# A change to a kernel

A Trainium2 kernel in Tile for eight cores. Each change is traced through the code before it is run; then its result is given, and at the end why.

## The inputs

From the reference program:

~~~python
kernel_name = 'mk_adaln_d2_jaxref_r8_f1f854'
~~~

The reference program's inputs, by name, type and shape, before any split over the cores:

~~~text
L0_attn_hidden_states: bfloat16 [2, 512, 512]
L0_attn_wq: bfloat16 [512, 512]
L0_attn_bq: bfloat16 [512]
L0_attn_wk: bfloat16 [512, 512]
L0_attn_bk: bfloat16 [512]
L0_attn_wv: bfloat16 [512, 512]
L0_attn_bv: bfloat16 [512]
L0_attn_wl: bfloat16 [512, 512]
L0_attn_bl: bfloat16 [512]
L0_ffn_base_w: bfloat16 [512, 512]
L0_ffn_base_b: bfloat16 [512]
L0_ffn_A: bfloat16 [64, 512]
L0_ffn_B: bfloat16 [16, 512, 64]
L0_ffn_router_w: bfloat16 [16, 512]
L0_c: bfloat16 [2, 512]
L0_wmod: bfloat16 [512, 3072]
L1_attn_w_qa: bfloat16 [512, 192]
L1_attn_g_qa: bfloat16 [192]
L1_attn_w_qb: bfloat16 [192, 6144]
L1_attn_w_kva: bfloat16 [512, 128]
L1_attn_g_kva: bfloat16 [64]
L1_attn_w_kvb: bfloat16 [64, 8192]
L1_attn_w_o: bfloat16 [4096, 512]
L1_ffn_W: bfloat16 [512, 512]
L1_ffn_lora_A: bfloat16 [32, 512]
L1_ffn_lora_B: bfloat16 [512, 32]
L1_ffn_magnitude: bfloat16 [512]
L1_c: bfloat16 [2, 512]
L1_wmod: bfloat16 [512, 3072]
~~~

## The kernel

This version passes the check below. Parts that the changes do not touch are left out, as marked.

~~~python
import numpy as np
import concourse.bass as bass
from concourse import mybir
BF = mybir.dt.bfloat16
F32 = mybir.dt.float32
ACT = mybir.ActivationFunctionType
ALU = mybir.AluOpType
AX = mybir.AxisListType.X
ALL8 = ("core_a", "core_b", "hbm")
def input_shard_spec():
    return {
        "L0_attn_hidden_states": ("core_a", ("core_b", "hbm"), None),
        "L0_wmod": (None, ALL8),
        "L1_wmod": (None, ALL8),
        "L0_attn_wq": (ALL8, None),
        "L0_attn_wk": (ALL8, None),
# ... lines 17 to 37 left out
        out[r, :, 0:64] = c
        out[r, :, 64:128] = s
        out[r, 0:64, 128:256] = c.T
        out[r, 64:128, 128:256] = c.T
        out[r, 0:64, 256:384] = s.T
        out[r, 64:128, 256:384] = s.T
    return out
def _consts():
    sele = np.zeros((16, 8, 128), np.float32)
    for i in range(8):
        for e2 in range(2):
            sele[2 * i + e2, i, 64 * e2 : 64 * e2 + 64] = 1.0
    return sele.reshape(16, 1024)
def kernel(tc, ins, outs):
    nc = tc.nc
    out = outs[0]
    from contextlib import ExitStack
    with ExitStack() as ctx:
        sb = ctx.enter_context(tc.sbuf_pool(name="sb", bufs=1))
        wk2 = ctx.enter_context(tc.sbuf_pool(name="wk2", bufs=2))
        wk4 = ctx.enter_context(tc.sbuf_pool(name="wk4", bufs=4))
        wk8 = ctx.enter_context(tc.sbuf_pool(name="wk8", bufs=8))
        pp = ctx.enter_context(tc.psum_pool(name="pp", bufs=1))
        TAGS = {
            "ln0xn": "lnxn", "ln1xn": "lnxn", "ln2xn": "lnxn", "ln3xn": "lnxn",
            "h0hf": "hf", "h1hf": "hf", "h0hi": "hi", "h1hi": "hi", "h2hi": "hi", "h3hi": "hi",
            "h0lo": "lo", "h1lo": "lo", "x4": "lo", "dg00": "dgA", "dg10": "dgA", "dg01": "dgB", "dg11": "dgB",
            "row00": "rowA", "row10": "rowA", "row01": "rowB", "row11": "rowB",
            "sS": "qz", "t4": "hf", "pT": "kz", "x2": "qT", "x3": "kT", "vz": "vz", "ctx_t": "vz", "cx": "vT",
            "kbd": "big", "L1W": "big", "wqk": "wqk", "effw": "wqk", "wvb": "wvb", "wsq": "wvb",
        }
        def T(shape, dt, name):
            return sb.tile(shape, dt, name=name, tag=TAGS.get(name, name))
        PB = {"A": 3, "B": 2, "O": 1, "T": 1, "Z": 1}
# ... lines 72 to 97 stand in the diff
        wm = [T([128, 4, 384], BF, f"wm{l}") for l in range(2)]
# ... lines 99 to 110 stand in the diff
        for i, n in enumerate(["L0_attn_bq", "L0_attn_bk", "L0_attn_bv", "L0_ffn_base_b"]):
            sp(out=brow[i : i + 1, :], in_=ins[n][:].rearrange("(o n) -> o n", o=1))
        idf = T([128, 128], F32, "idf")
        idb = T([128, 128], BF, "idb")
        zz = T([128, 512], BF, "zz")
        nhalf = T([128, 1], F32, "nhalf")
        phalf = T([128, 1], F32, "phalf")
        qz = T([128, 32, 32], F32, "qz")
        kz = T([128, 32, 32], F32, "kz")
        kbd = T([128, 4, 1024], F32, "kbd")
        vbd = T([128, 4, 17, 32], F32, "vbd")
        warm = T([128, 1], F32, "warm")
        nc.gpsimd.memset(idf[:], 0.0)
        nc.gpsimd.affine_select(out=idf[:], in_=idf[:], compare_op=ALU.not_equal, fill=1.0, base=0, pattern=[[-1, 128]], channel_multiplier=1)
        nc.vector.memset(zz[:], 0.0)
        nc.vector.tensor_copy(out=idb[:], in_=idf[:])
        nc.vector.memset(nhalf[:], -0.5)
        nc.vector.memset(phalf[:], 0.5)
        nc.scalar.activation(out=warm[:], in_=phalf[:], func=ACT.Exp)
# ... lines 130 to 136 stand in the diff
        cst_d = nc.inline_tensor(_consts(), name="cst_tab")
        cst = T([16, 1024], BF, "cst")
        def dummy(n):
# ... lines 140 to 152 stand in the diff
        for a in range(4):
# ... lines 154 to 160 stand in the diff
        nc.vector.tensor_tensor(out=csf[:], in0=psc[:, 0:16], in1=ce[:], op=ALU.mult)
        cshl = T([128, 2, 2, 4, 2], BF, "cshl")
        csv = csf[:].rearrange("p (a l b) -> p l a b", a=4, l=2)
        vcopy(out=cshl[:, :, 0, :, :], in_=csv)
        nc.vector.tensor_tensor(out=cshl[:, :, 1, :, :], in0=csv, in1=cshl[:, :, 0, :, :], op=ALU.subtract)
        def layernorm_a(xin, name, dt):
            st = T([128, 6], F32, name + "st")
            nc.vector.bn_stats(out=st[:], in_=xin[:])
            mv = T([128, 2], F32, name + "mv")
            nc.vector.bn_aggr(out=mv[:], in_=st[:])
            rs = T([128, 1], F32, name + "rs")
            nc.vector.tensor_scalar_add(rs[:], mv[:, 1:2], 1e-5)
            nc.gpsimd.tensor_tensor(out=rs[:], in0=rs[:], in1=nhalf[:], op=ALU.pow)
            return xin, mv, rs, name, dt
        def layernorm_b(t):
            xin, mv, rs, name, dt = t
            xn = T([128, 512], dt, name + "xn")
            nc.vector.tensor_scalar(out=xn[:], in0=xin[:], scalar1=mv[:, 0:1], scalar2=rs[:, 0:1], op0=ALU.subtract, op1=ALU.mult)
            return xn
        def layernorm(xin, name, dt):
            return layernorm_b(layernorm_a(xin, name, dt))
        def mod_send(l):
            sm = T([128, 6], F32, f"s_mod{l}")
            ps = P("A")
            for j in range(3):
                for a in range(4):
                    for n in range(2):
                        nc.tensor.matmul(
                            ps[:, 2 * j : 2 * j + 2],
                            lhsT=wm[l][:, a, 128 * j : 128 * j + 128],
                            rhs=cshl[:, l, n, a, :],
                            start=(a == 0 and n == 0),
                            stop=(a == 3 and n == 1),
                        )
# ... lines 195 to 205 stand in the diff
        vcopy(out=wB[0:1, 0, 0:6], in_=s_mod0[0:1, :])
        sp(out=wB[:], in_=ins["L0_ffn_B"][:, :, :].rearrange("e o r -> o e r"))
        wAR = T([80, 512], BF, "wAR")
        sp(out=wAR[0:64, :], in_=ins["L0_ffn_A"][:, :])
        sp(out=wAR[64:80, :], in_=ins["L0_ffn_router_w"][:, :])
        sp(out=wqb0[:], in_=ins["L1_attn_w_qb"][0:128, :])
        sp(out=wqb1[:], in_=ins["L1_attn_w_qb"][128:192, :])
        wkvb = T([64, 4, 256], BF, "wkvb")
        sp(out=wkvb[:], in_=ins["L1_attn_w_kvb"][:, :].rearrange("r (h d) -> r h d", h=4))
        wo = T([128, 4, 512], BF, "wo")
        sp(out=wo[:], in_=ins["L1_attn_w_o"][:, :].rearrange("(h p) n -> p h n", p=128))
        sp(out=wm[1][:], in_=ins["L1_wmod"][:, :].rearrange("(a p) n -> p a n", p=128))
        wW = T([64, 512], BF, "wW")
        sp(out=wW[:], in_=ins["L1_ffn_W"][:, :])
        lA = T([32, 512], BF, "lA")
        sp(out=lA[:], in_=ins["L1_ffn_lora_A"][:, :])
        lB = T([64, 32], BF, "lB")
        sp(out=lB[:], in_=ins["L1_ffn_lora_B"][:, :])
        magb = T([64, 1], BF, "magb")
        sp(out=magb[:], in_=ins["L1_ffn_magnitude"][:].rearrange("(p o) -> p o", o=1))
        wlat = T([128, 4, 320], BF, "wlat")
        sp(out=wlat[:, :, 0:128], in_=ins["L1_attn_w_kva"][:, :].rearrange("(a p) n -> p a n", p=128))
        sp(out=wlat[:, :, 128:320], in_=ins["L1_attn_w_qa"][:, :].rearrange("(a p) n -> p a n", p=128))
        gqb = T([128, 2], BF, "gqb")
        gq_d = ins["L1_attn_g_qa"][:].rearrange("(p o) -> p o", o=1)
        sp(out=gqb[:, 0:1], in_=gq_d[0:128, :])
        sp(out=gqb[0:64, 1:2], in_=gq_d[128:192, :])
        sp(out=gqb[64:128, 1:2], in_=gq_d[128:192, :])
# ... lines 234 to 242 stand in the diff
        nc.gpsimd.dma_start(out=rope[:], in_=rope_d[bass.ds(pid_g, 1), :, :].rearrange("a p n -> (a p) n"))
        nc.gpsimd.dma_start(out=cst[:], in_=cst_d[:, :])
        dummy(4)
        def mod_recv(l):
            m = T([128, 24], F32, f"m{l}")
            src = r_mod[l][:].rearrange("p r (j b) -> p (r j) b", j=3)
            vcopy(out=m[:].rearrange("p (k o) -> p k o", o=1), in_=src[:, :, bass.ds(bsel, 1)])
            mv = m[:].rearrange("p (h v a) -> p h v a", h=2, v=3)
            nc.vector.tensor_scalar_add(mv[:, :, 1, :], mv[:, :, 1, :], 1.0)
            return m
        def mod_gates(l, m):
            mv = m[:].rearrange("p (h v a) -> p h v a", h=2, v=3)
            g = T([128, 2, 4], F32, f"g{l}")
            sg = T([128, 2, 4], F32, f"sg{l}")
            ghl = T([128, 2, 2, 4], BF, f"ghl{l}")
            nc.vector.tensor_scalar(out=sg[:], in0=mv[:, :, 2, :], scalar1=0.0, scalar2=2.0, op0=ALU.is_ge, op1=ALU.mult)
            nc.vector.scalar_tensor_tensor(out=g[:], in0=mv[:, :, 2, :], scalar=-1.0, in1=mv[:, :, 2, :], op0=ALU.mult, op1=ALU.max)
            nc.vector.tensor_scalar_max(g[:], g[:], 0.25)
            nc.vector.scalar_tensor_tensor(out=g[:], in0=sg[:], scalar=-1.0, in1=g[:], op0=ALU.add, op1=ALU.mult)
            vcopy(out=ghl[:, 0, :, :], in_=g[:])
            nc.vector.tensor_tensor(out=ghl[:, 1, :, :], in0=g[:], in1=ghl[:, 0, :, :], op=ALU.subtract)
            return ghl
        def mod_rows(l, ghl):
            rows = []
            for h in range(2):
                ps = P("A")
                for a in range(4):
                    for n in range(2):
                        nc.tensor.matmul(
                            ps[:, 128 * a : 128 * a + 128],
                            lhsT=ghl[:, n, h, a : a + 1].to_broadcast([128, 128]),
                            rhs=idb[:],
                            start=(n == 0),
                            stop=(n == 1),
                        )
                row = T([128, 512], F32, f"row{l}{h}")
                acopy(out=row[:], in_=ps[:])
                rows.append(row)
            return rows
        def transpose_mod(xn, m, half, name, split, dum=0):
            pss = [P("A", F32 if split else BF) for _ in range(2)]
            hi = T([128, 512], BF, name + "hi")
            lo = T([128, 512], BF, name + "lo") if split else None
            hf = T([128, 512], F32, name + "hf") if split else hi
            for a in (0, 2, 1, 3):
                nc.tensor.transpose(pss[a // 2][:, 128 * (a % 2) : 128 * (a % 2) + 128], xn[:, 128 * a : 128 * a + 128], idf[:] if split else idb[:])
            if dum:
                dummy(dum)
            for a in (0, 2, 1, 3):
                s = slice(128 * a, 128 * a + 128)
                o = 12 * half + a
                i_ = pss[a // 2][:, 128 * (a % 2) : 128 * (a % 2) + 128]
                if a < 2:
                    nc.vector.tensor_scalar(out=hf[:, s], in0=i_, scalar1=m[:, o + 4 : o + 5], scalar2=m[:, o : o + 1], op0=ALU.mult, op1=ALU.add)
                else:
                    nc.scalar.activation(out=hf[:, s], in_=i_, func=ACT.Identity, scale=m[:, o + 4 : o + 5], bias=m[:, o : o + 1])
            if split:
                for s, e_ in ((slice(0, 256), vcopy), (slice(256, 512), acopy)):
                    e_(out=hi[:, s], in_=hf[:, s])
                    nc.vector.tensor_tensor(out=lo[:, s], in0=hf[:, s], in1=hi[:, s], op=ALU.subtract)
            return hi, lo
        m0 = mod_recv(0)
        hT, hTl = transpose_mod(xn0, m0, 0, "h0", True, 4)
        hTp = T([128, 512], BF, "hTp")
        hTlp = T([128, 512], BF, "hTlp")
        for a in range(4):
            s = slice(128 * a, 128 * a + 128)
            for d_, s_ in ((hTp, hT), (hTlp, hTl)):
                gcopy(out=d_[:, s].rearrange("p (c g j) -> p c g j", c=4, g=8), in_=s_[:, s].rearrange("p (j g c) -> p c g j", j=4, g=8))
# ... lines 312 to 324 stand in the diff
        nc.vector.transpose(out=kT[:], in_=kz[:].rearrange("p h d -> p (h d)"))
        psq = qkv(0, False)
        nc.scalar.mul(qz[:, :, 0:16], psq[:].rearrange("p (h d) -> p h d", h=32), 0.25)
        for j in range(4):
            s = slice(32 * j, 32 * j + 32)
            (vcopy, acopy, gcopy, vcopy)[j](out=kbd[s, j, :], in_=kT[s, :])
        s_q = T([128, 1152], BF, "s_q")
        wv0 = wqb0[:].rearrange("p (h n) -> p h n", h=4)
        wv1 = wqb1[:].rearrange("p (h n) -> p h n", h=4)
        q0 = s_q[:, 256:768].rearrange("p (k h n) -> p k h n", k=2, h=4)
        gcopy(out=q0[:, 0, :, :], in_=wv0[:, :, 128:192])
        gcopy(out=q0[:, 1, :, 0:32], in_=wv0[:, :, 160:192])
        gcopy(out=q0[:, 1, :, 32:64], in_=wv0[:, :, 128:160])
        for pr in range(2):
            q1 = s_q[64 * pr : 64 * pr + 64, 896:1152].rearrange("p (k h n) -> p k h n", k=2, h=2)
            w = wv1[:, 2 * pr : 2 * pr + 2, :]
            gcopy(out=q1[:, 0, :, :], in_=w[:, :, 128:192])
            gcopy(out=q1[:, 1, :, 0:32], in_=w[:, :, 160:192])
            gcopy(out=q1[:, 1, :, 32:64], in_=w[:, :, 128:160])
        qT = T([128, 1024], F32, "qT")
        nc.vector.transpose(out=qT[:], in_=qz[:].rearrange("p h d -> p (h d)"))
        psv = qkv(2, True)
        vz = T([128, 16, 32], F32, "vz")
# ... lines 348 to 353 stand in the diff
        qTv = qT[:].rearrange("p (h n) -> p n h", h=32)
        kbv = kbd[:].rearrange("p j (t n) -> p n j t", t=32)
        for hf_ in range(2):
            ps = P("A")
            for g in range(4):
                for c in range(4):
                    n = (hf_ * 4 + g) * 4 + c
                    nc.tensor.matmul(
                        ps[32 * c : 32 * c + 32, 128 * g : 128 * g + 128],
                        lhsT=qTv[:, n, :],
                        rhs=kbv[:, n, :, :],
                        start=True,
                        stop=True,
                        tile_position=(0, 32 * c),
                    )
            s = slice(512 * hf_, 512 * hf_ + 512)
            mx = nmx[:, 16 * hf_ : 16 * hf_ + 16]
            psv3 = ps[:].rearrange("p (g t) -> p g t", t=32)
            nc.vector.reduce_max(out=mx, in_=psv3, axis=AX)
            nc.vector.tensor_tensor(
# ... lines 374 to 382 stand in the diff
        for i in range(8):
            nc.tensor.transpose(ps[:, 64 * i : 64 * i + 64], wB[:, 2 * i : 2 * i + 2, :].rearrange("p e r -> p (e r)"), idb[0:64, 0:64])
        acopy(out=s_B[:].rearrange("p a n -> p (a n)"), in_=ps[:, 0:512])
        bcast(r_B, s_B)
        for hf_ in range(2):
            s = slice(512 * hf_, 512 * hf_ + 512)
            nc.vector.transpose(out=pT[:, s], in_=sS[:, s])
        pTv = pT[:].rearrange("p (g j h) -> p g j h", g=8, j=4)
        cx = T([128, 16, 32], F32, "cx")
        rec = T([128, 32], F32, "rec")
        vbv = vbd[:].rearrange("p c d n -> p n c d")
        for hf_ in range(2):
            ps = P("A")
            for g in range(4):
                for j in range(4):
                    nc.tensor.matmul(
                        ps[32 * j : 32 * j + 32, 68 * g : 68 * g + 68],
                        lhsT=pTv[:, hf_ * 4 + g, j, :],
                        rhs=vbv[:, (hf_ * 4 + g) * 4 + j, :, :],
                        start=True,
                        stop=True,
                        tile_position=(0, 32 * j),
                    )
            pv = ps[:, 0:272].rearrange("p (n d) -> p n d", d=17)
            rc = rec[:, 16 * hf_ : 16 * hf_ + 16]
            nc.vector.reciprocal(rc.unsqueeze(2), pv[:, :, 16:17])
            nc.vector.tensor_tensor(
                out=cx[:, :, 16 * hf_ : 16 * hf_ + 16].rearrange("p d n -> p n d"),
                in0=pv[:, :, 0:16],
                in1=rc.unsqueeze(2).to_broadcast([128, 16, 16]),
                op=ALU.mult,
            )
        ctx_t = T([128, 512], F32, "ctx_t")
        nc.vector.transpose(out=ctx_t[:].rearrange("p (h d) -> p d h", d=16), in_=cx[:])
        x1 = T([128, 512], F32, "x1")
        nc.vector.tensor_tensor(out=ctx_t[:], in0=ctx_t[:], in1=ga0[:], op=ALU.mult)
        nc.vector.tensor_tensor(out=x1[:], in0=ctx_t[:], in1=x0[:], op=ALU.add)
        ART = T([128, 4, 144], BF, "ART")
        ps = P("B", BF)
        for a in range(4):
            nc.tensor.transpose(ps[:, 80 * a : 80 * a + 80], wAR[:, 128 * a : 128 * a + 128], idb[0:80, 0:80])
        pv = ps[:, 0:320].rearrange("p (a n) -> p a n", a=4)
        acopy(out=ART[:, :, 0:64], in_=pv[:, :, 0:64])
        acopy(out=ART[:, :, 64:144], in_=pv[:, :, 0:80])
# ... lines 427 to 430 left out
        for hp in range(2):
            ps = P("B", BF)
            for h2 in range(2):
                h = 2 * hp + h2
                o = 320 * h2
                nc.tensor.transpose(ps[:, o : o + 128], wqb0[:, 192 * h : 192 * h + 128], idb[:])
                nc.tensor.transpose(ps[:, o + 128 : o + 192], wqb1[:, 192 * h : 192 * h + 128], idb[0:64, 0:64])
                nc.tensor.transpose(ps[:, o + 192 : o + 256], wkvb[:, h, 0:128], idb[0:64, 0:64])
                nc.tensor.transpose(ps[:, o + 256 : o + 320], wkvb[:, h, 128:256], idb[0:64, 0:64])
            pv = ps[:, 0:640].rearrange("p (h n) -> p h n", h=2)
            acopy(out=wT1[:, 2 * hp : 2 * hp + 2, :], in_=pv[:, :, 0:192])
            acopy(out=wkT[:, 2 * hp : 2 * hp + 2, :], in_=pv[:, :, 192:256])
            acopy(out=wvT[:, 2 * hp : 2 * hp + 2, :], in_=pv[:, :, 256:320])
        ps = P("B")
        for h in range(4):
            nc.tensor.matmul(ps[:, 64 * h : 64 * h + 64], lhsT=wT1[:, h, 0:128], rhs=wkT[:, h, :], start=True, stop=True)
        acopy(out=s_q[:, 0:256], in_=ps[:, 0:256])
        ps = P("B")
        for h in range(4):
            pr = h // 2
            nc.tensor.matmul(
                ps[64 * pr : 64 * pr + 64, 64 * (h % 2) : 64 * (h % 2) + 64],
                lhsT=wT1[:, h, 128:192],
                rhs=wkT[:, h, :],
                start=True,
                stop=True,
                tile_position=(0, 64 * pr),
            )
        acopy(out=s_q[:, 768:896], in_=ps[:, 0:128])
        bcast(r_q, s_q)
        s_o = T([128, 2, 512], BF, "s_o")
        for pr in range(2):
            ps = P("B")
            for h2 in range(2):
                h = 2 * pr + h2
                nc.tensor.matmul(ps[64 * h2 : 64 * h2 + 64, :], lhsT=wvT[:, h, :], rhs=wo[:, h, :], start=True, stop=True, tile_position=(0, 64 * h2))
# ... lines 467 to 488 stand in the diff
            nc.tensor.matmul(psl[:, 0:16], lhsT=h1[:, 128 * a : 128 * a + 128], rhs=ART[:, a, 128:144], start=(a == 0), stop=False)
        for a in range(4):
            nc.tensor.matmul(psr[:, 0:128], lhsT=ART[:, a, 0:128], rhs=h1[:, 128 * a : 128 * a + 128], start=(a == 0), stop=(a == 3))
        for a in range(4):
            nc.tensor.matmul(psl[:, 0:16], lhsT=h1l[:, 128 * a : 128 * a + 128], rhs=ART[:, a, 128:144], start=False, stop=(a == 3))
        resT = T([128, 128], BF, "resT")
        acopy(out=resT[:], in_=psr[:, 0:128])
# ... lines 496 to 508 stand in the diff
        nc.vector.max(out=mx8[:], in_=lg[:])
        nm1 = T([128, 1], F32, "nm1")
        nc.vector.tensor_scalar_mul(nm1[:], mx8[:, 0:1], -1.0)
        le = T([128, 16], F32, "le")
        lsum = T([128, 1], F32, "lsum")
        nc.scalar.activation(out=le[:], in_=lg[:], func=ACT.Exp, bias=nm1[:, 0:1], accum_out=lsum[:])
        em = T([128, 16], F32, "em")
        nc.vector.scalar_tensor_tensor(out=em[:], in0=lg[:], scalar=mx8[:, 1:2], in1=le[:], op0=ALU.is_ge, op1=ALU.mult)
        den = T([128, 1], F32, "den")
        nc.vector.reduce_sum(out=den[:], in_=em[:], axis=AX)
        nc.vector.scalar_tensor_tensor(out=den[:], in0=lsum[:], scalar=1e-6, in1=den[:], op0=ALU.mult, op1=ALU.add)
# ... lines 520 to 526 stand in the diff
        nc.tensor.transpose(pst[0:16, 0:128], comb[:], idb[:])
        combT = T([16, 128], BF, "combT")
        vcopy(out=combT[:], in_=pst[0:16, 0:128])
        zT = T([128, 8, 128], BF, "zT")
        sele = cst[:].rearrange("p (i n) -> p i n", i=8)
        for hf_ in range(2):
            ps = P("A")
            for i in range(4):
                nc.tensor.matmul(ps[:, 128 * i : 128 * i + 128], lhsT=sele[:, 4 * hf_ + i, :], rhs=combT[:], start=True, stop=True)
            nc.vector.tensor_tensor(
                out=zT[:, 4 * hf_ : 4 * hf_ + 4, :],
                in0=ps[:].rearrange("p (i n) -> p i n", i=4),
                in1=resT[:].unsqueeze(1).to_broadcast([128, 4, 128]),
                op=ALU.mult,
            )
        for i in range(8):
            nc.tensor.matmul(psf[:], lhsT=zT[:, i, :], rhs=r_B[:, :, i, :], start=False, stop=(i == 7))
        x2 = T([128, 512], F32, "x2")
        nc.vector.tensor_tensor(out=x2[:], in0=psf[:], in1=gb0[:], op=ALU.mult)
        nc.vector.tensor_tensor(out=x2[:], in0=x2[:], in1=x1[:], op=ALU.add)
# ... lines 547 to 562 stand in the diff
            nc.scalar.activation(out=sq[:], in_=ps[:, 0:n], func=ACT.Square, accum_out=ss[:])
            nc.gpsimd.tensor_tensor(out=ss[:], in0=ss[:], in1=phalf[:], op=ALU.pow)
            return ss
# ... lines 566 to 573 stand in the diff
        kr2 = T([128, 64], F32, "kr2")
# ... lines 575 to 644 stand in the diff
            nm = wk8.tile([128, 1], F32, name="nm")
            nc.vector.tensor_reduce(out=nm[:], in_=ps[:], axis=AX, op=ALU.max, negate=True)
            S_[h] = ps
            nm_[h] = nm
        def st_e(h):
            p = wk4.tile([128, 512], BF, name="pn")
            nc.scalar.activation(out=p[:], in_=S_[h][:], func=ACT.Exp, bias=nm_[h][:, 0:1])
            Pn[h] = p
        def st_t(h):
            if h % 2 == 0:
                ptp[h // 2] = P("B", BF)
            pt = ptp[h // 2]
            for kt in range(4):
                o = 512 * (h % 2) + 128 * kt
                nc.tensor.transpose(pt[:, o : o + 128], Pn[h][:, 128 * kt : 128 * kt + 128], idb[:])
        def st_ev(p):
            t = wk4.tile([128, 8, 128], BF, name="PT")
            (vcopy, acopy)[p % 2](out=t[:].rearrange("p a n -> p (a n)"), in_=ptp[p][:])
            PT[p] = t
        def st_pv(p):
            g = p // 2
            if p % 2 == 0:
                pos[g] = P("O")
            for h2 in range(2):
                o = 65 * (2 * (p % 2) + h2)
                for kt in range(4):
                    nc.tensor.matmul(pos[g][:, o : o + 65], lhsT=PT[p][:, 4 * h2 + kt, :], rhs=kvo[:, kt, 128:193], start=(kt == 0), stop=(kt == 3))
        def st_norm(g):
            pov = pos[g][:, 0:260].rearrange("p (h d) -> p h d", d=65)
            orc = wk2.tile([128, 4], F32, name="orc")
            nc.vector.reciprocal(orc[:].unsqueeze(2), pov[:, :, 64:65])
            on = wk2.tile([128, 4, 64], BF, name="on")
            nc.vector.tensor_tensor(out=on[:], in0=pov[:, :, 0:64], in1=orc[:].unsqueeze(2).to_broadcast([128, 4, 64]), op=ALU.mult)
            ons[g] = on
        def st_ot(g):
# ... lines 680 to 693 stand in the diff
            if 0 <= h < NH:
                st_t(h)
                if h % 2 == 1:
# ... lines 697 to 714 stand in the diff
        xn3 = layernorm(x3, "ln3", BF)
# ... lines 716 to 722 stand in the diff
            s = slice(256 * hf_, 256 * hf_ + 256)
            for a in range(4):
                nc.tensor.matmul(ps[:, 0:256], lhsT=h3T[:, 128 * a : 128 * a + 128], rhs=r_W[:, 4 * hf_ : 4 * hf_ + 4, a, :], start=(a == 0), stop=(a == 3))
            nc.vector.tensor_tensor(out=t4[:, s], in0=ps[:, 0:256], in1=gb1[:, s], op=ALU.mult)
            nc.vector.tensor_tensor(out=x4[:, s], in0=t4[:, s], in1=x3[:, s], op=ALU.add)
# ... lines 728 to 732 stand in the diff
~~~

## The check

Each version is built for the chip and then run in the instruction-level simulator with its race detector on. The run must end, and the outputs must be finite and agree with the reference within bounds. A version can fail by a data race, a semaphore race, a deadlock, NaN or inf, wrong values, a read of memory that it has not written, or a refusal by the build. The simulator fills memory that was never written with NaN and refuses most reads of bytes that still belong to an earlier tile. Tile gives a tile its slot at its first write; tiles of one tag take their slots in the order in which the code first writes them, while other ready work may be reordered; a deadlock over slots is found when the kernel is built. The race detector takes semaphore waits and drains, with what follows from them, as order. Queue order serves between TensorE's matmuls and transposes, except in the row-tile case below; on another engine it does not order a compute instruction's write after an earlier compute instruction's read, whatever the distance. It also counts as data races, when nothing orders them, two engines on one PSUM bank and 32-partition quadrant, reads included; two matmuls from different row tiles of one tiling mode into one bank and quadrant; and two Pool instructions in which different Q7 cores both read or both write the same 16 partitions, the cores being counted from each operand's start partition. A wait on an engine's compute instruction covers its earlier compute instructions. Most reads of SBUF or PSUM bytes last written under another tensor's name are refused, padding included.

## Change 1, to the kernel above

~~~diff
--- before.py
+++ after.py
@@ -72,26 +72,27 @@
         def P(tag, dt=F32):
             return pp.tile([128, 512] if dt is F32 else [128, 1024], dt, name="ps" + tag, tag=tag, bufs=PB[tag])
         r_mod = [T([128, 8, 6], F32, f"r_mod{l}") for l in range(2)]
-        r_qk = T([128, 8, 4, 128], BF, "r_qk")
-        r_vb = T([128, 8, 4, 128], BF, "r_vb")
+        r_qk = T([128, 2, 8, 4, 64], BF, "r_qk")
+        r_vb = T([128, 2, 8, 4, 64], BF, "r_vb")
         r_B = T([128, 8, 8, 64], BF, "r_B")
         r_W = T([128, 8, 4, 64], BF, "r_W")
         r_q = T([128, 8, 1152], BF, "r_q")
         r_o = T([128, 8, 2, 512], BF, "r_o")
         r_kv = T([128, 8, 194], BF, "r_kv")
-        r_out = r_qk
+        r_out = r_qk[:].rearrange("p t r a n -> p (t r a n)").rearrange("p (r n) -> p r n", r=8)
         shared = r_mod + [r_qk, r_vb, r_B, r_W, r_q, r_o, r_kv]
         cc = ctx.enter_context(
-            tc.collective(replica_groups=[list(range(8))], shared_outs=[t[:] for t in shared], sems=11)
+            tc.collective(replica_groups=[list(range(8))], shared_outs=[t[:] for t in shared], sems=13)
         )
         nsem = [0]
         def bcast(dst, src):
             s = cc.sems[nsem[0]]
             nsem[0] += 1
+            dst = dst if isinstance(dst, bass.AP) else dst[:]
             nd = len(dst.shape) - 2
             f = " ".join("abcd"[:nd])
-            inc = cc.remote_dma_broadcast_einops(dst[:], src[:], remote_sem=s, repeat=f"R p {f} -> S p R {f}")
-            cc.wait_inc(s, inc, acquire=[dst[:]])
+            inc = cc.remote_dma_broadcast_einops(dst, src[:], remote_sem=s, repeat=f"R p {f} -> S p R {f}")
+            cc.wait_inc(s, inc, acquire=[dst])
         ctx.enter_context(tc.manual_schedule())
         c4 = T([4, 512], BF, "c4")
         wqk = T([128, 512], BF, "wqk")
@@ -99,12 +100,12 @@
         x0 = T([128, 512], BF, "x0")
         wvb = T([128, 512], BF, "wvb")
         sp = nc.sync.dma_start
-        nc.scalar.dma_start(out=wqk[0:64, :], in_=ins["L0_attn_wq"][:, :])
-        sp(out=c4[0:2, :], in_=ins["L0_c"][:, :])
-        nc.scalar.dma_start(out=wqk[64:128, :], in_=ins["L0_attn_wk"][:, :])
-        sp(out=c4[2:4, :], in_=ins["L1_c"][:, :])
+        nc.scalar.dma_start(out=c4[0:2, :], in_=ins["L0_c"][:, :])
+        nc.scalar.dma_start(out=c4[2:4, :], in_=ins["L1_c"][:, :])
         sp(out=wm[0][:], in_=ins["L0_wmod"][:, :].rearrange("(a p) n -> p a n", p=128))
+        sp(out=wqk[0:64, :], in_=ins["L0_attn_wk"][:, :])
         sp(out=x0[:], in_=ins["L0_attn_hidden_states"][0, :, :])
+        sp(out=wqk[64:128, :], in_=ins["L0_attn_wq"][:, :])
         sp(out=wvb[0:64, :], in_=ins["L0_attn_wv"][:, :])
         sp(out=wvb[64:128, :], in_=ins["L0_ffn_base_w"][:, :])
         brow = T([4, 512], BF, "brow")
@@ -130,7 +131,7 @@
         pid_g = nc.gpsimd.partition_id()
         pid_v = nc.vector.partition_id()
         bsel = pid_v // 4
-        nc.vector.memset(kbd[:, 0:2, :], 0.0)
+        nc.vector.memset(qz[:, :, 16:32], 0.0)
         nc.gpsimd.memset(kbd[:, 2:4, :], 0.0)
         rope_d = nc.inline_tensor(_rope_tables(), name="rope_tab")
         rope = T([128, 384], F32, "rope")
@@ -140,13 +141,17 @@
             ps = P("O")
             for _ in range(n):
                 nc.tensor.matmul(ps[:], lhsT=idb[:], rhs=zz[:], start=True, stop=True)
-        def transpose_shard(src, name, ev):
-            dst = T([128, 4, 128], BF, name)
+        def transpose_shard(src, names, evs):
             ps = P("B", BF)
             for a in range(4):
                 nc.tensor.transpose(ps[:, 128 * a : 128 * a + 128], src[:, 128 * a : 128 * a + 128], idb[:])
-            ev(out=dst[:].rearrange("p a n -> p (a n)"), in_=ps[:, 0:512])
-            return dst
+            pv = ps[:, 0:512].rearrange("p (a t n) -> p a t n", a=4, t=2)
+            res = []
+            for t, ev in enumerate(evs):
+                dst = T([128, 4, 64], BF, names[t])
+                ev(out=dst[:], in_=pv[:, :, t, :])
+                res.append(dst)
+            return res
         vcopy, acopy, gcopy = nc.vector.tensor_copy, nc.scalar.copy, nc.gpsimd.tensor_copy
         dummy(3)
         psc = P("A", BF)
@@ -154,7 +159,7 @@
             nc.tensor.transpose(psc[:, 4 * a : 4 * a + 4], c4[:, 128 * a : 128 * a + 128], idb[0:4, 0:4])
         ce = T([128, 16], F32, "ce")
         nc.scalar.activation(out=ce[:], in_=psc[:, 0:16], func=ACT.Exp, scale=-1.0)
-        s_qk = transpose_shard(wqk, "s_qk", acopy)
+        s_k, s_q0 = transpose_shard(wqk, ("s_k", "s_q0"), (acopy, acopy))
         nc.vector.tensor_scalar_add(ce[:], ce[:], 1.0)
         nc.vector.reciprocal(ce[:], ce[:])
         csf = T([128, 16], F32, "csf")
@@ -195,11 +200,11 @@
             vcopy(out=sm[:], in_=ps[:, 0:6])
             bcast(r_mod[l], sm)
             return sm
-        dummy(0)
         xn0 = layernorm_a(x0, "ln0", F32)
         s_mod0 = mod_send(0)
-        bcast(r_qk, s_qk)
-        s_vb = transpose_shard(wvb, "s_vb", acopy)
+        bcast(r_qk[:, 0], s_k)
+        bcast(r_qk[:, 1], s_q0)
+        s_v, s_b = transpose_shard(wvb, ("s_v", "s_b"), (acopy, acopy))
         wB = T([64, 16, 64], BF, "wB")
         wqb0 = T([128, 768], BF, "wqb0")
         wqb1 = T([64, 768], BF, "wqb1")
@@ -234,9 +239,9 @@
         gkv = T([128, 64], BF, "gkv")
         sp(out=gkv[:], in_=ins["L1_attn_g_kva"][:].rearrange("(o n) -> o n", o=1).to_broadcast([128, 64]))
         xn0 = layernorm_b(xn0)
-        nc.vector.memset(qz[:, :, 16:32], 0.0)
         nc.vector.memset(kz[:, :, 16:32], 0.0)
-        bcast(r_vb, s_vb)
+        bcast(r_vb[:, 0], s_v)
+        bcast(r_vb[:, 1], s_b)
         nc.gpsimd.memset(vbd[:], 0.0)
         for c in range(4):
             nc.gpsimd.memset(vbd[32 * c : 32 * c + 32, c, 16, :], 1.0)
@@ -312,13 +317,13 @@
         def qkv(i, perm):
             ps = P("B")
             nc.tensor.matmul(ps[:], lhsT=idb[0:4, i : i + 1].to_broadcast([4, 128]), rhs=brow[:], start=True, stop=False)
-            r = r_qk if i < 2 else r_vb
-            k = i % 2
+            r = (r_qk[:, 1], r_qk[:, 0], r_vb[:, 0])[i]
             for n, src in enumerate(((hTp, hTlp) if perm else (hT, hTl))):
                 for a in range(4):
-                    nc.tensor.matmul(ps[:], lhsT=src[:, 128 * a : 128 * a + 128], rhs=r[:, :, a, 64 * k : 64 * k + 64], start=False, stop=(n == 1 and a == 3))
+                    nc.tensor.matmul(ps[:], lhsT=src[:, 128 * a : 128 * a + 128], rhs=r[:, :, a, :], start=False, stop=(n == 1 and a == 3))
             return ps
         ghl0 = mod_gates(0, m0)
+        nc.vector.memset(kbd[:, 0:2, :], 0.0)
         psk = qkv(1, False)
         acopy(out=kz[:, :, 0:16], in_=psk[:].rearrange("p (h d) -> p h d", h=32))
         kT = T([128, 1024], F32, "kT")
@@ -348,6 +353,9 @@
         acopy(out=vz[:].rearrange("p d t -> p t d"), in_=psv[:].rearrange("p (t d) -> p t d", d=16))
         vT = T([128, 512], F32, "vT")
         nc.vector.transpose(out=vT[:], in_=vz[:].rearrange("p d t -> p (d t)"))
+        for c in range(4):
+            s = slice(32 * c, 32 * c + 32)
+            (gcopy, acopy, gcopy, acopy)[c](out=vbd[s, c, 0:16, :].rearrange("p d n -> p (d n)"), in_=vT[s, :])
         sS = T([128, 1024], F32, "sS")
         pT = T([128, 1024], F32, "pT")
         nmx = T([128, 32], F32, "nmx")
@@ -374,9 +382,6 @@
                 out=sS[:, s].rearrange("p (g t) -> p g t", t=32), in0=psv3, in1=mx.unsqueeze(2).to_broadcast([128, 16, 32]), op=ALU.subtract
             )
             nc.scalar.activation(out=sS[:, s], in_=sS[:, s], func=ACT.Exp)
-        for c in range(4):
-            s = slice(32 * c, 32 * c + 32)
-            (gcopy, acopy, gcopy, acopy)[c](out=vbd[s, c, 0:16, :].rearrange("p d n -> p (d n)"), in_=vT[s, :])
         ga0, gb0 = mod_rows(0, ghl0)
         s_B = T([128, 8, 64], BF, "s_B")
         ps = P("B", BF)
@@ -467,22 +472,9 @@
             acopy(out=s_o[:, pr, :], in_=ps[:])
         xn1 = layernorm_a(x1, "ln1", F32)
         bcast(r_o, s_o)
-        lBT = T([32, 64], BF, "lBT")
-        ps = P("B", BF)
-        nc.tensor.transpose(ps[0:32, 0:64], lB[:], idb[0:64, 0:64])
-        acopy(out=lBT[:], in_=ps[0:32, 0:64])
-        psW = P("B")
-        nc.tensor.matmul(psW[0:64, :], lhsT=lBT[:], rhs=lA[:], start=True, stop=False)
-        nc.tensor.matmul(psW[0:64, :], lhsT=idb[0:64, 0:64], rhs=wW[:], start=False, stop=True)
-        wsq = T([64, 512], BF, "wsq")
-        wss = T([64, 1], F32, "wss")
-        nc.scalar.activation(out=wsq[:], in_=psW[0:64, :], func=ACT.Square, accum_out=wss[:])
-        nc.gpsimd.tensor_tensor(out=wss[:], in0=wss[:], in1=nhalf[0:64, :], op=ALU.pow)
-        nc.gpsimd.tensor_tensor(out=wss[:], in0=wss[:], in1=magb[:], op=ALU.mult)
-        effw = T([64, 512], BF, "effw")
-        nc.scalar.mul(effw[:], psW[0:64, :], wss[:, 0:1])
         xn1 = layernorm_b(xn1)
         h1, h1l = transpose_mod(xn1, m0, 1, "h1", True)
+        dummy(4)
         psl = P("T")
         psr = P("B")
         for a in range(4):
@@ -496,13 +488,7 @@
         psf = P("Z")
         nc.tensor.matmul(psf[:], lhsT=idb[0:4, 3:4].to_broadcast([4, 128]), rhs=brow[:], start=True, stop=False)
         for a in range(4):
-            nc.tensor.matmul(psf[:], lhsT=h1[:, 128 * a : 128 * a + 128], rhs=r_vb[:, :, a, 64:128], start=False, stop=False)
-        s_W = T([128, 4, 64], BF, "s_W")
-        ps = P("B", BF)
-        for a in range(4):
-            nc.tensor.transpose(ps[:, 64 * a : 64 * a + 64], effw[:, 128 * a : 128 * a + 128], idb[0:64, 0:64])
-        acopy(out=s_W[:].rearrange("p a n -> p (a n)"), in_=ps[:, 0:256])
-        bcast(r_W, s_W)
+            nc.tensor.matmul(psf[:], lhsT=h1[:, 128 * a : 128 * a + 128], rhs=r_vb[:, 1, :, a, :], start=False, stop=False)
         lg = T([128, 16], F32, "lg")
         vcopy(out=lg[:], in_=psl[:, 0:16])
         mx8 = T([128, 8], F32, "mx8")
@@ -520,7 +506,7 @@
         nc.vector.reciprocal(den[:], den[:])
         comb = T([128, 16], BF, "comb")
         nc.vector.tensor_scalar(out=comb[:], in0=em[:], scalar1=den[:, 0:1], scalar2=0.5, op0=ALU.mult, op1=ALU.mult)
-        dummy(2)
+        dummy(4)
         m1 = mod_recv(1)
         ghl1 = mod_gates(1, m1)
         pst = P("T", BF)
@@ -547,16 +533,23 @@
         gq = T([128, 2], F32, "gq")
         xn2 = layernorm(x2, "ln2", BF)
         nc.vector.tensor_scalar_mul(gq[:], gqb[:], 192.0 ** -0.5)
-        dummy(6)
+        dummy(4)
         ga1, gb1 = mod_rows(1, ghl1)
+        lBT = T([32, 64], BF, "lBT")
+        ps = P("B", BF)
+        nc.tensor.transpose(ps[0:32, 0:64], lB[:], idb[0:64, 0:64])
+        acopy(out=lBT[:], in_=ps[0:32, 0:64])
+        psW = P("B")
+        nc.tensor.matmul(psW[0:64, :], lhsT=lBT[:], rhs=lA[:], start=True, stop=False)
+        nc.tensor.matmul(psW[0:64, :], lhsT=idb[0:64, 0:64], rhs=wW[:], start=False, stop=True)
+        wsq = T([64, 512], BF, "wsq")
+        wss = T([64, 1], F32, "wss")
+        nc.scalar.activation(out=wsq[:], in_=psW[0:64, :], func=ACT.Square, accum_out=wss[:])
+        nc.gpsimd.tensor_tensor(out=wss[:], in0=wss[:], in1=nhalf[0:64, :], op=ALU.pow)
+        nc.gpsimd.tensor_tensor(out=wss[:], in0=wss[:], in1=magb[:], op=ALU.mult)
+        effw = T([64, 512], BF, "effw")
+        nc.scalar.mul(effw[:], psW[0:64, :], wss[:, 0:1])
         h2T, _ = transpose_mod(xn2, m1, 0, "h2", False)
-        pkv = P("B")
-        for a in range(4):
-            nc.tensor.matmul(pkv[:, 0:128], lhsT=h2T[:, 128 * a : 128 * a + 128], rhs=wlat[:, a, 0:128], start=(a == 0), stop=(a == 3))
-        pq = P("B")
-        for a in range(4):
-            nc.tensor.matmul(pq[:, 0:192], lhsT=h2T[:, 128 * a : 128 * a + 128], rhs=wlat[:, a, 128:320], start=(a == 0), stop=(a == 3))
-        dummy(3)
         def rms_sq(ps, n, name):
             sq = T([128, n], BF, name + "sq")
             ss = T([128, 1], F32, name + "ss")
@@ -566,8 +559,21 @@
         def rms_inv(ss, n):
             nc.vector.tensor_scalar(out=ss[:], in0=ss[:], scalar1=float(n) ** -0.5, scalar2=1e-6, op0=ALU.mult, op1=ALU.add)
             nc.vector.reciprocal(ss[:], ss[:])
+        pq = P("B")
+        for a in range(4):
+            nc.tensor.matmul(pq[:, 0:192], lhsT=h2T[:, 128 * a : 128 * a + 128], rhs=wlat[:, a, 128:320], start=(a == 0), stop=(a == 3))
+        pkv = P("B")
+        for a in range(4):
+            nc.tensor.matmul(pkv[:, 0:128], lhsT=h2T[:, 128 * a : 128 * a + 128], rhs=wlat[:, a, 0:128], start=(a == 0), stop=(a == 3))
+        dummy(4)
+        qri = rms_sq(pq, 192, "qri")
         kri = rms_sq(pkv, 64, "kri")
-        qri = rms_sq(pq, 192, "qri")
+        s_W = T([128, 4, 64], BF, "s_W")
+        ps = P("B", BF)
+        for a in range(4):
+            nc.tensor.transpose(ps[:, 64 * a : 64 * a + 64], effw[:, 128 * a : 128 * a + 128], idb[0:64, 0:64])
+        acopy(out=s_W[:].rearrange("p a n -> p (a n)"), in_=ps[:, 0:256])
+        bcast(r_W, s_W)
         kvn = T([128, 128], BF, "kvn")
         s_kv = T([128, 194], BF, "s_kv")
         kr1 = T([128, 64], F32, "kr1")
@@ -575,70 +581,80 @@
         nc.vector.tensor_tensor(out=kr1[:], in0=pkv[:, 64:128], in1=rope[:, 0:64], op=ALU.mult)
         nc.vector.tensor_tensor(out=kr2[:, 0:32], in0=pkv[:, 96:128], in1=rope[:, 64:96], op=ALU.mult)
         nc.vector.tensor_tensor(out=kr2[:, 32:64], in0=pkv[:, 64:96], in1=rope[:, 96:128], op=ALU.mult)
-        nc.vector.tensor_tensor(out=kvn[:, 64:128], in0=kr1[:], in1=kr2[:], op=ALU.add)
-        rms_inv(kri, 64)
-        nc.vector.scalar_tensor_tensor(out=kvn[:, 0:64], in0=pkv[:, 0:64], scalar=kri[:, 0:1], in1=gkv[:], op0=ALU.mult, op1=ALU.mult)
-        pst = P("T", BF)
-        nc.tensor.transpose(pst[:, 0:128], kvn[:], idb[:])
         rms_inv(qri, 192)
         qcn = T([128, 256], BF, "qcn")
         nc.vector.tensor_scalar(out=qcn[:, 0:192], in0=pq[:, 0:192], scalar1=qri[:, 0:1], scalar2=None, op0=ALU.mult)
-        acopy(out=s_kv[:, 0:128], in_=pst[:, 0:128])
-        acopy(out=s_kv[:, 128:192], in_=kvn[:, 0:64])
-        nc.scalar.activation(out=s_kv[:, 192:194], in_=kvn[:, 0:2], func=ACT.Identity, scale=0.0, bias=1.0)
-        bcast(r_kv, s_kv)
         vcopy(out=qcn[:, 192:256], in_=qcn[:, 128:192])
         pst = P("T", BF)
         for i in range(2):
             nc.tensor.transpose(pst[:, 128 * i : 128 * i + 128], qcn[:, 128 * i : 128 * i + 128], idb[:])
-        dummy(2)
+        nc.vector.tensor_tensor(out=kvn[:, 64:128], in0=kr1[:], in1=kr2[:], op=ALU.add)
         qcT = T([128, 2, 128], BF, "qcT")
         for i in range(2):
             nc.vector.tensor_scalar(out=qcT[:, i, :], in0=pst[:, 128 * i : 128 * i + 128], scalar1=gq[:, i : i + 1], scalar2=None, op0=ALU.mult)
+        rms_inv(kri, 64)
+        nc.vector.scalar_tensor_tensor(out=kvn[:, 0:64], in0=pkv[:, 0:64], scalar=kri[:, 0:1], in1=gkv[:], op0=ALU.mult, op1=ALU.mult)
+        acopy(out=s_kv[:, 128:192], in_=kvn[:, 0:64])
+        nc.scalar.activation(out=s_kv[:, 192:194], in_=kvn[:, 0:2], func=ACT.Identity, scale=0.0, bias=1.0)
         cosT = rope[:, 128:256].unsqueeze(1).to_broadcast([128, 4, 128])
         sinT = rope[:, 256:384].unsqueeze(1).to_broadcast([128, 4, 128])
         L1W = T([128, 32, 128], BF, "L1W")
         QT = [L1W[:, 16 * i : 16 * i + 16, :] for i in range(2)]
-        for i in range(2):
-            banks = {}
-            for kind, tags in ((1, "BB"), (2, "AA"), (0, "AT")):
-                bk = banks[kind] = [P(t) for t in tags]
-                c1 = 768 + 128 * kind
-                for pr in range(2):
-                    c0 = 256 * kind + 128 * pr
-                    for r in range(4):
-                        nc.tensor.matmul(bk[pr][:, 128 * r : 128 * r + 128], lhsT=r_q[:, 4 * i + r, c0 : c0 + 128], rhs=qcT[:, 0, :], start=(r == 0), stop=False)
+        banks, t12 = {}, {}
+        def q_mm(i, kind, prs, tags):
+            c1 = 768 + 128 * kind
+            for pr, tag in zip(prs, tags):
+                banks[i, kind, pr] = P(tag)
+                c0 = 256 * kind + 128 * pr
                 for r in range(4):
-                    for pr in range(2):
-                        s = slice(64 * pr, 64 * pr + 64)
-                        nc.tensor.matmul(
-                            bk[pr][:, 128 * r : 128 * r + 128],
-                            lhsT=r_q[s, 4 * i + r, c1 : c1 + 128],
-                            rhs=qcT[s, 1, :],
-                            start=False,
-                            stop=(r == 3),
-                            tile_position=(64 * pr, 0),
-                        )
+                    nc.tensor.matmul(banks[i, kind, pr][:, 128 * r : 128 * r + 128], lhsT=r_q[:, 4 * i + r, c0 : c0 + 128], rhs=qcT[:, 0, :], start=(r == 0), stop=False)
+            for r in range(4):
+                for pr in prs:
+                    s = slice(64 * pr, 64 * pr + 64)
+                    nc.tensor.matmul(
+                        banks[i, kind, pr][:, 128 * r : 128 * r + 128],
+                        lhsT=r_q[s, 4 * i + r, c1 : c1 + 128],
+                        rhs=qcT[s, 1, :],
+                        start=False,
+                        stop=(r == 3),
+                        tile_position=(64 * pr, 0),
+                    )
+        def q_ev(i, kind, pr):
+            bv = banks[i, kind, pr][:].rearrange("p (r n) -> p r n", r=4)
             qv = QT[i].rearrange("p (r q h) n -> p r q h n", r=4, q=2)
-            t12 = {}
-            for kind, tab in ((1, cosT), (2, sinT)):
-                for pr in range(2):
-                    t = wk4.tile([128, 4, 128], BF, name="t12")
-                    nc.vector.tensor_tensor(out=t[:], in0=banks[kind][pr][:].rearrange("p (r n) -> p r n", r=4), in1=tab, op=ALU.mult)
-                    t12[kind, pr] = t
-            for pr in range(2):
-                av = banks[0][pr][:].rearrange("p (r n) -> p r n", r=4)
+            if kind:
+                t = wk4.tile([128, 4, 128], BF, name="t12")
+                nc.vector.tensor_tensor(out=t[:], in0=bv, in1=(cosT, sinT)[kind - 1], op=ALU.mult)
+                t12[kind, pr] = t
+            else:
                 for h2 in range(2):
-                    s = slice(64 * h2, 64 * h2 + 64)
-                    acopy(out=qv[0:64, :, pr, h2, :], in_=av[s, :, :])
-                    (nc.vector, nc.gpsimd)[h2].tensor_tensor(out=qv[64:128, :, pr, h2, :], in0=t12[1, pr][s], in1=t12[2, pr][s], op=ALU.add)
-            if i == 0:
-                kvo = T([128, 4, 194], BF, "kvo")
-                vcopy(out=kvo[:], in_=r_kv[:].rearrange("p (b r) n -> p b r n", b=2)[:, bass.ds(bsel, 1), :, :].rearrange("p b r n -> p (b r) n"))
+                    acopy(out=qv[0:64, :, pr, h2, :], in_=bv[64 * h2 : 64 * h2 + 64, :, :])
+        def q_add(i, pr, engs):
+            qv = QT[i].rearrange("p (r q h) n -> p r q h n", r=4, q=2)
+            for h2 in range(2):
+                s = slice(64 * h2, 64 * h2 + 64)
+                engs[h2].tensor_tensor(out=qv[64:128, :, pr, h2, :], in0=t12[1, pr][s], in1=t12[2, pr][s], op=ALU.add)
+        q_mm(0, 1, (0, 1), "BB")
+        pst = P("T", BF)
+        nc.tensor.transpose(pst[:, 0:128], kvn[:], idb[:])
+        acopy(out=s_kv[:, 0:128], in_=pst[:, 0:128])
+        bcast(r_kv, s_kv)
+        q_mm(0, 2, (0, 1), "AA")
+        q_mm(0, 0, (0, 1), "AT")
+        q_ev(0, 1, 0)
+        q_ev(0, 2, 0)
+        q_add(0, 0, (nc.vector, nc.gpsimd))
+        q_ev(0, 1, 1)
+        q_ev(0, 2, 1)
+        q_add(0, 1, (nc.vector, nc.gpsimd))
+        q_ev(0, 0, 0)
+        q_ev(0, 0, 1)
+        kvo = T([128, 4, 194], BF, "kvo")
+        vcopy(out=kvo[:], in_=r_kv[:].rearrange("p (b r) n -> p b r n", b=2)[:, bass.ds(bsel, 1), :, :].rearrange("p b r n -> p (b r) n"))
         psy = P("Z")
         KTv = kvo[:, :, 0:128]
         NH = 32
-        S_, nm_, Pn, PT, pos, ons, oTs, ptp = {}, {}, {}, {}, {}, {}, {}, {}
+        S_, nm_, Pn, PT, pos, ons, oTs, ptp, otp = {}, {}, {}, {}, {}, {}, {}, {}, {}
         def st_s(h):
             ps = P("A")
             nc.tensor.matmul(ps[:], lhsT=QT[h // 16][:, h % 16, :], rhs=KTv, start=True, stop=True)
@@ -680,14 +696,17 @@
             pst = P("T", BF)
             for pr in range(2):
                 nc.tensor.transpose(pst[:, 128 * pr : 128 * pr + 128], ons[g][:, 2 * pr : 2 * pr + 2, :].rearrange("p h d -> p (h d)"), idb[:])
+            otp[g] = pst
+        def st_oc(g):
             oT = wk2.tile([128, 2, 128], BF, name="oT")
-            acopy(out=oT[:].rearrange("p a n -> p (a n)"), in_=pst[:, 0:256])
+            acopy(out=oT[:].rearrange("p a n -> p (a n)"), in_=otp[g][:, 0:256])
             oTs[g] = oT
         def st_out(g):
             for pr in range(2):
                 k = 2 * g + pr
                 nc.tensor.matmul(psy[:], lhsT=oTs[g][:, pr, :], rhs=r_o[:, g, pr, :], start=(k == 0), stop=(k == 15))
-        for k in range(NH + 12):
+        units = {2: (1, 0), 4: (2, 0), 6: (1, 1), 8: (2, 1), 10: (0, 0), 12: (0, 1)}
+        for k in range(NH + 13):
             if k < NH:
                 st_s(k)
             h = k - 3
@@ -697,18 +716,28 @@
                     st_ev(h // 2)
             if k < NH:
                 st_e(k)
-            h = k - 7
+            h = k - 9
             if 0 <= h < NH and h % 4 == 3:
                 st_norm(h // 4)
-            h = k - 6
+            if k in units:
+                kind, pr = units[k]
+                q_mm(1, kind, (pr,), "A")
+                q_ev(1, kind, pr)
+                if kind == 2:
+                    q_add(1, pr, (nc.gpsimd, nc.gpsimd))
+            h = k - 7
             if 0 <= h < NH and h % 2 == 1:
                 st_pv(h // 2)
-            h = k - 9
+            h = k - 10
             if 0 <= h < NH and h % 4 == 3:
                 st_ot(h // 4)
-            h = k - 10
+            h = k - 11
+            if 0 <= h < NH and h % 4 == 3:
+                st_oc(h // 4)
+            h = k - 12
             if 0 <= h < NH and h % 4 == 3:
                 st_out(h // 4)
+        dummy(8)
         x3 = T([128, 512], F32, "x3")
         nc.vector.tensor_tensor(out=x3[:], in0=psy[:], in1=ga1[:], op=ALU.mult)
         nc.vector.tensor_tensor(out=x3[:], in0=x3[:], in1=x2[:], op=ALU.add)
@@ -716,7 +745,7 @@
         h3T, _ = transpose_mod(xn3, m1, 1, "h3", False)
         t4 = T([128, 512], F32, "t4")
         x4 = T([128, 512], BF, "x4")
-        ro = r_out[:].rearrange("p r a n -> p r (a n)")
+        ro = r_out
         od = out[:, :, :].rearrange("b s n -> (b s) n").rearrange("(r p) n -> p r n", p=128)
         for hf_ in range(2):
             ps = P("B")
@@ -728,5 +757,5 @@
             k = cc.sems[nsem[0]]
             nsem[0] += 1
             inc = cc.remote_dma_broadcast_einops(ro[:, :, s], x4[:, s], remote_sem=k, repeat="R p f -> S p R f")
-            cc.wait_inc(k, inc, acquire=[r_out[:]])
+            cc.wait_inc(k, inc, acquire=[ro[:, :, s]])
             sp(out=od[:, :, s], in_=ro[:, :, s])
~~~

### Trace

**Step 1. The diff, hunk by hunk.**
- `r_qk`, `r_vb` become `[128, 2, 8, 4, 64]`; `r_out` is a flat view of `r_qk`; `sems` goes 11 to 13; `bcast` accepts an AP.
- `c4` loads move to the ACT queue; `wqk` loads move to sync with k in rows 0:64 and q in 64:128.
- `memset` of `qz[:, :, 16:32]` moves early; that of `kbd[:, 0:2]` moves late.
- `transpose_shard` gives two tiles (`s_k`, `s_q0`, `s_v`, `s_b`), with four broadcasts in place of two.
- `qkv` picks a half of `r_qk` or `r_vb`; the copies into `vbd` move before the scores.
- The `lBT`/`psW`/`effw` block moves after `mod_rows(1)`; `s_W` and its broadcast move after `rms_sq`.
- `pq` comes before `pkv`; the q path comes before the kv path; `q_mm`, `q_ev`, `q_add` replace the loop; i=1 is spread over `units` in the attention loop.
- Loop lags change, `st_oc` is new, and dummies change. The final acquire narrows to `ro[:, :, s]`.

**Step 2. Semaphores.** Broadcasts: r_mod 2, r_qk 2, r_vb 2, r_B, r_q, r_o, r_W, r_kv = 11, plus two output halves = 13. `nsem` reaches 13 and `sems=13`. Each increment has its own semaphore, so no wait can be met by another's.

**Step 3. Shapes of the new broadcasts.** `r_qk[:, 0]` is `[128, 8, 4, 64]`, so nd = 2 and the pattern is `R p a b -> S p R a b`, with source `s_k` `[128, 4, 64]`. They match. For `r_mod`, nd is 1 as before. Tiles take `dst[:]`, APs pass through.

**Step 4. Are q and k swapped?** Rows 0:64 of `wqk` hold wk. After the transpose, columns 0:64 of each 128 are k, and `pv[:, :, 0, :]` goes to `s_k`, then to `r_qk[:, 0]`. `(r_qk[:, 1], r_qk[:, 0], r_vb[:, 0])[i]` gives q for 0, k for 1, v for 2. The base weight is `r_vb[:, 1, :, a, :]`, matching rows 64:128 of `wvb`. Each rhs is 8 x 64 = 512 columns. The values agree.

**Step 5. Moved memsets and copies.** `qz[:, :, 16:32]` is zeroed before `transpose(out=qT...)`, and no earlier tile holds tag `qz`. `kbd[:, 0:2]` is zeroed before the copies `kbd[s, j, :]` for j = 0, 1, and those precede `kbv`. The `vbd` copies follow the `vT` transpose and the `vbd` memsets on Pool. The Pool order of these copies does not change, since no printed Pool instruction stood between the two places. Tile orders the overlapping writes.

**Step 6. Slots of tag B around `s_W` (2 buffers).** Sequence: `ps` for lBT, `psW`, `pq`, `pkv`, then `ps = P("B", BF)` for `s_W`. The first two are finished by `acopy(lBT)` and `scalar.mul(effw)`. At the fifth tile, `pq` and `pkv` are both live: `kr1`, `qcn` and `kvn[:, 0:64]` read them further down the code. Is this a cycle? The transposes of `effw` need `pq` or `pkv` released. The last reader of `pq` is the Vector `qcn` op, which needs `rms_inv(qri)`, and through it `sq` on ACT and `pow` on Pool. Both are issued in `rms_sq`, before `s_W`. `kr1` and `kr2` need only `pkv` and `rope`. None of these needs a PE, ACT or Pool instruction placed after the `effw` transposes, so each engine can keep its own order: PE waits, Vector runs through `qcn`, then PE goes on. The wait goes one way. Here it would close into a deadlock if slots had to be granted in one global code order. This remains the main risk.

**Step 7. Next tiles of B, A and T.** `q_mm(0, 1, (0, 1), "BB")` needs the `s_W` bank (freed by its `acopy`) and `pkv` (last reader `kvn[:, 0:64]`, already placed). The `kvn` transpose takes T after both `qcT` ops read the earlier `pst`. "AA" and "AT" take three A slots, and T after `acopy(s_kv[:, 0:128])`. The `q_ev` calls read all six banks before `st_s(0)`.

**Step 8. Attention loop.**
- Bank A: at k = 2, `st_s(2)` and then the unit tile. Every reader is placed in the same trip, so 3 slots suffice.
- Bank O (1 slot): `pos[g]` is first written at k = 8 + 4g and finished at k = 10 + 4g; `st_norm(g)` is at k = 12 + 4g. `pos[g+1]` is also written at k = 12 + 4g, and `st_norm` stands before `st_pv` in the trip.
- T (1 slot): `st_ot` at 13 + 4g, `st_oc` at 14 + 4g, next `st_ot` at 17 + 4g.
- `PT`: pair p is written at 2p + 4 and read at 2p + 8; pair p + 4 is written at 2p + 12, with 4 slots. `pn` h is read at h + 3, and h + 4 is written later.
- Last: g = 7 normalises at k = 40, transposes at 41, copies at 42 and outputs at 43; the range runs to 44.

**Step 9. Is QT[1] complete in time?** Units end at k = 12 with kind 0, pr 1. The first read is h = 16. `q_add(1, 0)` at k = 4 has `t12[1,0]` from k = 2; `q_add(1, 1)` at k = 8 has k = 6. All of `qv[0:64]` and `qv[64:128]` for both pr and h2 is written.

**Step 10. Pool as second engine of `q_add`.** Operands are SBUF bf16. For h2 = 0 the inputs are partitions 0:64 and the output 64:128; for h2 = 1 both are 64:128. Counted from each start, cores 0 to 3 serve the same chunks of 64:128 in both, so no chunk changes core between them.

**Step 11. Row tiles.** A single-pr unit puts K = 128 matmuls and then only tile `(64*pr, 0)` into its bank. The paired form sends the two row tiles to different banks. Two row tiles of one tiling mode writing one bank and quadrant at the same time is the case that the Trainium skill's PSUM page calls a collision, and it does not arise. `start=(r == 0)` clears the bank once; r = 1 to 3 then overwrite clear bits, as that page describes.

**Step 12. Output view.** `r_out` is `[128, 8, 512]` over all 4096 elements of `r_qk`. Can a peer write while this core still reads `r_qk`? A peer's `x4` depends on attention over `r_kv`, which this core sent only after `x2`, downstream of its q and k matmuls. The narrowed acquire covers exactly what `sp(out=od[:, :, s], ...)` reads, and the other half is disjoint bytes.

**Step 13. Moved LoRA block and names.** `effw` reuses `wqk` and `wsq` reuses `wvb`, both after the transposes that read the old tiles. `s_k`, `s_q0`, `s_v`, `s_b` are new tags of 512 bytes each, replacing two of 1024. `c4` on the ACT queue is a plain HWDGE load.

**Step 14. Weighing.** No certain fault was found. The riskiest new access is the `s_W` transpose into tag B with `pq` and `pkv` live; the `qcn` read of `pq`, which depends on nothing after that transpose, closes it. A build deadlock there is the next likeliest outcome. The forecast is a pass.

Verdict before the run: it passes the check (chance of passing: 77 in 100).

### Result

The version passed the check.

## Why change 1 passed

A near version read memory that it had not written, or went out of bounds:

~~~text
concourse.bass_interp.WorkerFailure: Worker process crashed during simulation: 1 (exit code 1), 2 (exit code 1), 3 (exit code 1), 4 (exit code 1), 5 (exit code 1), 6 (exit code 1), 7 (exit code 1), 8 (exit code 1)
Worker 1 raised RuntimeError: Attempt to read data for sbuf tensor r_W_114 (id: 11) accessed memory that's uninitialized
(The other workers' errors are in this exception's `raised`, and on stderr.)
~~~

From that version to this one:

~~~diff
--- before.py
+++ after.py
@@ -566,7 +566,13 @@
         for a in range(4):
             nc.tensor.matmul(pkv[:, 0:128], lhsT=h2T[:, 128 * a : 128 * a + 128], rhs=wlat[:, a, 0:128], start=(a == 0), stop=(a == 3))
-        dummy(6)
+        dummy(4)
         qri = rms_sq(pq, 192, "qri")
         kri = rms_sq(pkv, 64, "kri")
+        s_W = T([128, 4, 64], BF, "s_W")
+        ps = P("B", BF)
+        for a in range(4):
+            nc.tensor.transpose(ps[:, 64 * a : 64 * a + 64], effw[:, 128 * a : 128 * a + 128], idb[0:64, 0:64])
+        acopy(out=s_W[:].rearrange("p a n -> p (a n)"), in_=ps[:, 0:256])
+        bcast(r_W, s_W)
         kvn = T([128, 128], BF, "kvn")
         s_kv = T([128, 194], BF, "s_kv")
~~~

The place where this change could most easily have broken is `r_W`. The change deletes the old block that built `s_W` and called `bcast(r_W, s_W)` before `lg`, yet the last FFN matmul still reads `rhs=r_W[:, 4 * hf_ : 4 * hf_ + 4, a, :]`. That broadcast is the only printed writer of `r_W`.

This version puts the block back after `kri = rms_sq(pkv, 64, "kri")`: four transposes of `effw`, `acopy` into `s_W`, then `bcast(r_W, s_W)`. Its `cc.wait_inc(s, inc, acquire=[dst])` makes this core's later reads of `r_W` wait for the announced count, though the call itself holds no engine.

The near version's diff shows exactly those lines absent. Its run stopped with "sbuf tensor r_W_114 ... accessed memory that's uninitialized". The other edit there, `dummy(6)` to `dummy(4)`, only issues matmuls on `zz` into a scratch bank, so it does not explain the message.

The rule comes from the check and the message: most reads of unwritten memory are refused, the final matmul's read of `r_W` among them. The restored block also takes a tag B bank (`PB` gives 2) while `pq` and `pkv` still have readers. The pass shows that this wait resolves in the build and simulator; the chip is not run.

The trace in hindsight. The forecast was right. Step 6 did the most work: the `s_W` transposes wait for a B slot, and the `qcn` read of `pq` needs nothing after them; the pass settles that doubt. The writer of `r_W`, which decides the near version, appears in step 1's list of moves, in step 2's count of 11 broadcasts plus 2 output halves, and in step 6 as a slot question; no step followed it from the deleted block to the final matmul. Recounted: `pos[g]` at 8 + 4g, `st_norm` at 12 + 4g, last output at 43. The reason in step 12 holds through the wait: `kvo` takes only the four slices of `r_kv` that `bsel` picks, so the values in the attention of a peer in the other group of four do not depend on this core's `r_kv`, but `acquire=[dst]` makes that `kvo` copy wait for the announced count on the whole of `r_kv`. The conclusion holds through `r_W` too: every peer's final matmuls wait for the announced count on the whole of `r_W`, and this core's `effw` transposes stand after its q and k matmuls on TensorE. Step 6 partly left open how slots are granted.

To carry over. When a change moves a block that fills and broadcasts a shared buffer, check that the fill and its one `bcast` still stand before the buffer's reader, then check the PSUM slot at the new place.
